# A change to a kernel

A Trainium2 kernel in Tile. Each change is traced through the code before it is run; then its result is given, and at the end why.

## The inputs

From the reference program:

~~~python
kernel_name = 'mk_prb_d1_jaxref_r4_c800f6'
_drawn_inputs = setup_inputs
def setup_inputs(seed: int=0):
    np.random.seed(seed)
    _w = jnp.asarray
    def _L0_attn_setup():
        import jax, jax.numpy as jnp
        import numpy as np
        B, S, D = (2, 512, 256)
        N_HEADS, N_KV_HEADS = (16, 4)
        HEAD_DIM = D // N_HEADS
        KV_GROUPS = N_HEADS // N_KV_HEADS
        ROPE_BASE = 10000.0
        def _apply_rope(t, cos, sin):
            t1, t2 = jnp.split(t, 2, axis=-1)
            return jnp.concatenate([t1 * cos - t2 * sin, t1 * sin + t2 * cos], axis=-1)
        key = jax.random.key(seed)
        ks = jax.random.split(key, 5)
        s = 0.02
        return {'x': jax.random.normal(ks[0], (B, S, D), dtype=jnp.float32), 'wq': jax.random.normal(ks[1], (D, D), dtype=jnp.float32) * s, 'wk': jax.random.normal(ks[2], (D, N_KV_HEADS * HEAD_DIM), dtype=jnp.float32) * s, 'wv': jax.random.normal(ks[3], (D, N_KV_HEADS * HEAD_DIM), dtype=jnp.float32) * s, 'wo': jax.random.normal(ks[4], (D, D), dtype=jnp.float32) * s}
    _L0_attn_in = _L0_attn_setup()
    def _L0_ffn_setup():
        import jax, jax.numpy as jnp
        import numpy as np
        B, N, D = (4, 512, 256)
        SPARSITY = 0.01
        key = jax.random.key(seed)
        k1, k2, k3 = jax.random.split(key, 3)
        x = jax.random.normal(k1, (B, N, D), dtype=jnp.float32)
        spatial = jax.random.normal(k2, (D, D), dtype=jnp.float32) * 0.02
        freq = jnp.fft.fft(spatial, axis=-1)
        k = int(D * SPARSITY)
        mag = jnp.abs(freq)
        kth = jax.lax.top_k(mag, k)[0][:, -1:]
        w_sparse = jnp.where(mag >= kth, freq, 0.0 + 0j)
        bias = jax.random.normal(k3, (D,), dtype=jnp.float32) * 0.01
        return {'x': x, 'w_freq_real': jnp.real(w_sparse).astype(jnp.float32), 'w_freq_imag': jnp.imag(w_sparse).astype(jnp.float32), 'bias': bias}
    _L0_ffn_in = _L0_ffn_setup()
    _d = {'L0_attn_x': _L0_attn_in['x'], 'L0_attn_wq': _L0_attn_in['wq'], 'L0_attn_wk': _L0_attn_in['wk'], 'L0_attn_wv': _L0_attn_in['wv'], 'L0_attn_wo': _L0_attn_in['wo'], 'L0_ffn_w_freq_real': _L0_ffn_in['w_freq_real'], 'L0_ffn_w_freq_imag': _L0_ffn_in['w_freq_imag'], 'L0_ffn_bias': _L0_ffn_in['bias']}
    _x0 = _d['L0_attn_x']
    _d['L0_attn_x'] = jax.random.normal(jax.random.fold_in(jax.random.key(seed), 1), (2, 2048, 256), dtype=_x0.dtype)
    del _x0
    return _d
def setup_inputs(seed=0):
    import zlib
    import numpy as np
    out = dict(_drawn_inputs(seed))
    spreads = {}
    factors = {'L0_attn_wq': 8.0,
     'L0_attn_wk': 8.0,
     'L0_attn_wv': 8.0,
     'L0_attn_wo': 8.0,
     'L0_ffn_bias': 27.383}
    for name, (base, spread) in spreads.items():
        noise = np.random.default_rng([zlib.crc32(name.encode()), seed]).standard_normal(out[name].shape)
        drawn = base * np.exp(spread * noise) if base else spread * noise
        out[name] = jnp.asarray(drawn.astype(out[name].dtype))
    for name, factor in factors.items():
        out[name] = (out[name] * factor).astype(out[name].dtype)
    return out
~~~

## The kernel

This version passes the check below. Parts that the changes do not touch are left out, as marked.

~~~python
from contextlib import ExitStack
import numpy as np
import concourse.bass as bass
import concourse.tile as tile
from concourse import mybir
from concourse.masks import make_identity
from concourse._compat import with_exitstack
F32 = mybir.dt.float32
BF16 = mybir.dt.bfloat16
AF = mybir.ActivationFunctionType
ALU = mybir.AluOpType
AX = mybir.AxisListType
PSUM = bass.MemoryType.PSUM
P = 128
EPS = 1e-5
NEG = -1e30
@with_exitstack
def tile_attn_plus_spectral_ffn(
    ctx: ExitStack,
    tc: tile.TileContext,
    x: bass.AP,
    wq: bass.AP,
# ... lines 23 to 31 left out
):
    nc = tc.nc
    _, S, D = x.shape
    B = x.shape[0]
    DH = 16
    HALF = DH // 2
    NKV = wk.shape[1] // DH
    NH = D // DH
    NG = NH // NKV
    KVD = NKV * DH
    QD = 32
    SB = 512
    NI = SB // P
    NJ = S // SB
    NK = D // P
    SCALE = DH ** -0.5
    NC = NK + 1
    HP = P // 2
    QPART = "hmlhmhm"
    KPART = "hhhmmll"
    KC = DH * len(QPART)
    KA = KC + 3
    ES = 8
    blocks = [(b, j) for j in range(NJ) for b in range(B)]
    NB = len(blocks)
    at_block = {bj: n for n, bj in enumerate(blocks)}
    const = ctx.enter_context(tc.tile_pool(name="const", bufs=1))
    work = ctx.enter_context(tc.tile_pool(name="work", bufs=1))
    dram = ctx.enter_context(tc.tile_pool(name="dram", bufs=2, space=bass.MemoryType.DRAM))
    ps_st = ctx.enter_context(tc.tile_pool(name="ps_st", bufs=3, space=PSUM))
    ps_s = ctx.enter_context(tc.tile_pool(name="ps_s", bufs=2, space=PSUM))
    ps_av = ctx.enter_context(tc.tile_pool(name="ps_av", bufs=1, space=PSUM))
    clock = {e: 0.0 for e in ("pe", "dve", "act", "pool", "sp")}
    LATE = {"pe": 0.2, "dve": 0.12, "act": 0.15, "pool": 0.12}
    there = {}
    ring, used = {}, {}
    def slots(tag, size):
        ring[tag], used[tag] = size, 0
        for k in range(-size, 0):
            there[tag, k] = 0.0
    def take_slot(tag):
        used[tag] += 1
        return used[tag] - 1
    def slot(tag, more=0):
        return tag, used[tag] + more - ring[tag]
    def ready(needs):
        if any(k not in there for k in needs):
            return None
        return max((there[k] for k in needs), default=0.0)
    def use(eng, us, needs=(), gives=()):
        clock[eng] = max(clock[eng], ready(needs)) + us
        for k in gives:
            there[k] = clock[eng] + LATE[eng]
    LANES = 8
    moved, lane = {}, {}
    def send(eng, kb, needs, gives, late=0.1):
        mine = lane.setdefault(eng == "pool", [0.0] * LANES)
        clock[eng] = max(clock[eng], mine[0])
        clock[eng] = max(clock[eng], ready(needs)) + (0.75 if eng == "pool" else 0.62)
        moved[eng] = max(moved.get(eng, 0.0), clock[eng] + 1.5) + 0.008 * kb
        mine.append(moved[eng] + 0.1)
        mine.pop(0)
        for k in gives:
            there[k] = moved[eng] + late
    for tag, size in (
        ("st", 3), ("s", 2), ("av", 1), ("es", ES), ("raw", 3), ("sw", 3), ("xt", 2), ("xnT", 3),
        ("qst", 8), ("inv", 2), ("attT", 2), ("avs", 3), ("xr", 3), ("part", 3), ("den", 2),
    ):
        slots(tag, size)
    def bank(name, dt=F32):
        return ps_st.tile([P, SB * 4 // mybir.dt.size(dt)], dt, tag="st", name=name)
    def through_bank(us, needs, eng, eng_us, gives, eng_needs=()):
        k = take_slot("st")
        use("pe", us, (*needs, ("st", k - ring["st"])), [("ps", k)])
        use(eng, eng_us, (("ps", k), *eng_needs), [("st", k), *gives])
    order = ctx.enter_context(tc.manual_schedule())
    def product(to, lhsT, rhs, start, stop):
        for q in range(0, P, QD):
            nc.tensor.matmul(
                to[q : q + QD], lhsT[:, q : q + QD], rhs, start=start, stop=stop
            )
    def block_rows(n):
        b, j = blocks[n]
        return x[b, j * SB : (j + 1) * SB, :].rearrange("(i p) d -> p i d", p=P)
    xt = {}
    def load_x(n):
        send("sp", 512, [slot("xt")], [("xt", "in", n)])
        take_slot("xt")
        xt[n] = work.tile([P, NI, D], F32, tag="xt", bufs=2, name=f"xt{n}")
        nc.sync.dma_start(out=xt[n], in_=block_rows(n))
    take_slot("qst"), take_slot("qst")
    load_x(0)
    wkv_sb = work.tile([P, NK, 2, KVD], F32, tag="qst", bufs=8, name="wkv_sb")
    nc.scalar.dma_start(out=wkv_sb[:, :, 0, :], in_=wk.rearrange("(c p) n -> p c n", p=P))
    wq_sb = work.tile([P, NK, D], F32, tag="qst", bufs=8, name="wq_sb")
    nc.scalar.dma_start(out=wq_sb, in_=wq.rearrange("(c p) n -> p c n", p=P))
    nc.scalar.dma_start(out=wkv_sb[:, :, 1, :], in_=wv.rearrange("(c p) n -> p c n", p=P))
    trig = const.tile([P, S // P, 3, HALF], F32, name="trig")
# ... lines 130 to 132 left out
    ident = const.tile([P, P], F32, name="ident")
    make_identity(nc, ident)
    neg_half = const.tile([P, NI], F32, name="neg_half")
    nc.gpsimd.memset(neg_half, -0.5)
    ident_h = const.tile([P, P], BF16, name="ident_h")
    nc.vector.tensor_copy(ident_h, ident)
    mask = const.tile([P, P], BF16, name="mask")
    nc.gpsimd.memset(mask, 0.0)
    nc.gpsimd.affine_select(
        out=mask, in_=mask, pattern=[[-1, P]], compare_op=ALU.is_ge, fill=NEG, base=0,
        channel_multiplier=1,
    )
    mask_t = const.tile([P, P], BF16, name="mask_t")
# ... lines 146 to 148 left out
        channel_multiplier=-1,
    )
    swap = const.tile([P, P], F32, name="swap")
# ... lines 152 to 157 left out
    wo_sb = const.tile([P, NK, D], F32, name="wo_sb")
    bias_sb = const.tile([P, D], F32, name="bias_sb")
    def load_late():
        for name, src, tag, bufs in (
            ("wre", w_re, "inv", 2), ("dc", dft[0], "inv", 2),
            ("wim", w_im, "attT", 2), ("ds", dft[1], "avs", 3),
        ):
            take_slot(tag)
            spec[name] = work.tile([P, NK, D], F32, tag=tag, bufs=bufs, name=name)
            nc.gpsimd.dma_start(out=spec[name], in_=src.rearrange("(c p) n -> p c n", p=P))
            send("pool", 256, (), ["spec"])
        nc.gpsimd.dma_start(out=wo_sb, in_=wo.rearrange("(c p) n -> p c n", p=P))
        nc.gpsimd.dma_start(out=bias_sb, in_=bias.partition_broadcast(P))
    rstd, shift, mv = {}, {}, {}
    def row_stats(n, i):
        if i == 0:
            mv[n] = work.tile([P, NI, 2], F32, tag="mv", bufs=2, name=f"mv{n}")
        st = work.tile([P, 6], F32, tag="bn", bufs=3, name=f"bn{n}_{i}")
        nc.vector.bn_stats(st, xt[n][:, i, :])
        nc.vector.bn_aggr(mv[n][:, i, :], st)
        use("dve", 0.53, [("xt", "in", n)], [("mv", n)])
    def row_power(n):
        rstd[n] = work.tile([P, NI], F32, tag="rs", bufs=2, name=f"rs{n}")
        nc.gpsimd.tensor_scalar(rstd[n], mv[n][:, :, 1], EPS, None, ALU.add)
        nc.gpsimd.tensor_tensor(rstd[n], rstd[n], neg_half, ALU.pow)
        use("pool", 1.35, [("mv", n)], [("rs", n)])
    def row_shift(n):
        shift[n] = work.tile([P, NI], F32, tag="sh", bufs=2, name=f"sh{n}")
        nc.vector.scalar_tensor_tensor(
            shift[n], mv[n][:, :, 0], -1.0, rstd[n], ALU.mult, ALU.mult
        )
        use("dve", 0.2, [("rs", n)], [("sh", n)])
    wp = const.tile([P, NK, NC, P], F32, name="wp")
# ... lines 191 to 205 left out
    def rotary_table(j):
        ex = []
        def expand():
            at = []
            for a in range(2):
                ex.append(work.tile([P, NI, P], F32, tag="raw", bufs=3, name=f"trx{j}_{a}"))
                at.append(slot("raw"))
                take_slot("raw")
            for f in range(2):
                for a, e, k in ((0, 0, 0), (0, 1, 0), (1, 0, 2), (1, 1, 1)):
                    cols = f * HP + e * QD
                    wide = (
                        trig[:, j * NI : (j + 1) * NI, k, :]
                        .unsqueeze(3)
                        .to_broadcast([P, NI, HALF, NKV])
                    )
                    nc.vector.tensor_reduce(
                        ex[a][:, :, cols : cols + QD].rearrange("p i (d h) -> p i d h", h=NKV),
                        wide.unsqueeze(4), AX.X, ALU.max,
                    )
            use("dve", 1.15, at, [("trx", j)])
            there["trx slots", j] = used["raw"]
        def turn(a):
            if a == 0:
                cs[j] = work.tile([P, 2, SB], F32, tag="cs", bufs=2, name=f"cs{j}")
            ps = bank(f"ps_tr{j}_{a}")
            for i in range(NI):
                nc.tensor.transpose(ps[:, i * P : (i + 1) * P], ex[a][:, i, :], ident)
            nc.scalar.copy(cs[j][:, a, :], ps)
            through_bank(0.47, [("trx", j)], "act", 0.48, [("cs", j, a)])
            there["raw", there["trx slots", j] - 2 + a] = clock["pe"]
        return expand, turn
    mff = const.tile([P, NK, D], F32, name="mff")
    def spectral_matrix():
        wre, wim, dc, ds_ = (spec[k] for k in ("wre", "wim", "dc", "ds"))
        neg_s = work.tile([P, NK, D], F32, tag="xr", bufs=3, name="neg_s")
        at_ = work.tile([P, NK, D], F32, tag="xr", bufs=3, name="at_")
        et_ = work.tile([P, NK, D], F32, tag="xr", bufs=3, name="et_")
        nc.scalar.mul(neg_s, ds_, -1.0)
        use("act", 0.48, ["spec"], ["neg_s"])
        first_xr = used["xr"]
        for _ in range(3):
            take_slot("xr")
        pieces = []
        def left(o, name, dst, parts):
            cols = slice(o * P, (o + 1) * P)
            ps = bank(f"ps_ff{o}")[:, :D]
            for a, (w, f) in enumerate(parts):
                for c in range(NK):
                    product(
                        ps, w[:, c, cols], f[:, c, :],
                        start=(a == 0 and c == 0), stop=(a == 1 and c == NK - 1),
                    )
            nc.scalar.mul(dst[:, o, :], ps, 1.0 / D)
            through_bank(1.87, ["neg_s"], "act", 0.29, [("left", o, name)])
        def right(r):
            cols = slice(r * P, (r + 1) * P)
            ps = bank(f"ps_mff{r}")[:, :D]
            for a, (w, f) in enumerate(((at_, dc), (et_, neg_s))):
                for c in range(NK):
                    product(
                        ps, w[:, c, cols], f[:, c, :],
                        start=(a == 0 and c == 0), stop=(a == 1 and c == NK - 1),
                    )
            nc.scalar.copy(mff[:, r, :], ps)
            lefts = [("left", o, name) for o in range(NK) for name in ("at", "et")]
            through_bank(1.87, lefts, "act", 0.29, [("mff", r)])
            if r == NK - 1:
                for tag, k in (
                    ("inv", 0), ("inv", 1), ("attT", 0), ("avs", 0),
                    ("xr", first_xr), ("xr", first_xr + 1), ("xr", first_xr + 2),
                ):
                    there[tag, k] = clock["pe"]
# ... lines 279 to 282 left out
        for r in range(NK):
            pieces.append((lefts, lambda r=r: right(r)))
        return pieces
    xnT, va, kst, qst = {}, {}, {}, {}
    def ones(n):
        e, eng, us = (nc.vector, "dve", 2.7) if n == 0 else (nc.gpsimd, "pool", 2.5)
        va[n] = const.tile([P, NI, NKV, QD], F32, tag=f"va{n}", name=f"va{n}")
        e.memset(va[n], 1.0)
        kst[n] = const.tile([P, NKV, SB], BF16, tag=f"kst{n}", name=f"kst{n}")
        for h in range(NKV):
            e.memset(kst[n][96:P, h, :], 1.0)
        use(eng, us, (), [("ones", n)])
    def project(n):
        b, j = blocks[n]
        e, eng = (nc.vector, "dve") if n == 0 else (nc.gpsimd, "pool")
        MULT, SUB, CAST, NORM = (0.72, 0.72, 0.46, 0.33) if n == 0 else (1.23, 1.13, 0.63, 0.53)
        raw, sw, swp, part, ra, at = {}, {}, {}, {}, {}, {}
        sends = []
        streams.append(sends)
        def later(out, in_, kb, needs, gives):
            def go():
                nc.sync.dma_start(out=out, in_=in_)
                send("sp", kb, needs, gives)
            sends.append((-1, -1, "sp", needs, [], go))
        def norm(i):
            e.tensor_scalar(
                xt[n][:, i, :], xt[n][:, i, :], rstd[n][:, i : i + 1], shift[n][:, i : i + 1],
                ALU.mult, ALU.add,
            )
            use(eng, NORM, [("sh", n)], [("xn", n, i)])
        def transpose_x(c):
            if c == 0:
                xnT[n] = work.tile([P, NK, SB], F32, tag="xnT", bufs=3, name=f"xnT{n}")
                take_slot("xnT")
            ps = bank(f"ps_x{n}_{c}")
            for i in range(NI):
                nc.tensor.transpose(
                    ps[:, i * P : (i + 1) * P], xt[n][:, i, c * P : (c + 1) * P], ident
                )
            nc.scalar.copy(xnT[n][:, c, :], ps)
            through_bank(0.47, [("xn", n, i) for i in range(NI)], "act", 0.48, [("xnT", n, c)])
            if c == NK - 1:
                there["xt", n] = clock["pe"]
        def features(c):
            ps = bank(f"ps_q{n}_{c}")
            for k in range(NK):
                product(
                    ps, wp[:, k, c, :], xnT[n][:, k, :], start=(k == 0), stop=(k == NK - 1)
                )
            raw[c] = work.tile([P, SB], F32, tag="raw", bufs=3, name=f"raw{n}_{c}")
            at[c] = take_slot("raw")
            nc.scalar.copy(raw[c], ps)
            through_bank(
                1.83, ["wp", *(("xnT", n, k) for k in range(NK))], "act", 0.48, [("raw", "in", n, c)],
                [("raw", at[c] - ring["raw"])],
            )
            if n >= 2:
                other_half(c)
        def rows(c):
            return HP if c == NK else P
        def other_half(c):
            sw[c] = work.tile([P, SB], F32, tag="sw", bufs=3, name=f"sw{n}_{c}")
            at[c, "sw"] = take_slot("sw")
            free = ("sw", at[c, "sw"] - ring["sw"])
            if n < 2:
                ps = bank(f"ps_sw{n}_{c}")
                product(ps, swap, raw[c], start=True, stop=True)
                if n == 0:
                    swp[c] = ps
                    at[c, "st"] = take_slot("st")
                    use(
                        "pe", 0.95, [("raw", "in", n, c), ("st", at[c, "st"] - ring["st"])],
                        [("sw", "in", n, c)],
                    )
                else:
                    nc.scalar.copy(sw[c], ps)
                    through_bank(
                        0.95, [("raw", "in", n, c)], "act", 0.48, [("sw", "in", n, c)], [free]
                    )
                return
            for base in range(0, rows(c), HP):
                one, two = slice(base, base + QD), slice(base + QD, base + HP)
                last = [("sw", "in", n, c)] if base + HP == rows(c) else []
                needs = [("raw", "in", n, c), free]
                later(sw[c][one, :], raw[c][two, :], 64, needs, [])
                later(sw[c][two, :], raw[c][one, :], 64, needs, last)
        def proj_v():
            ps = bank(f"ps_v{n}")
            pv = ps[:, : NI * KVD].rearrange("p (i n) -> p i n", i=NI)
            for i in range(NI):
                nc.tensor.transpose(
                    pv[:, i, :], raw[NK][HP:P, i * P : (i + 1) * P], ident[HP:P, HP:P]
                )
            nc.scalar.copy(va[n][:, :, :, 0:DH], pv.rearrange("p i (h d) -> p i h d", d=DH))
            through_bank(
                0.35, [("raw", "in", n, NK), ("ones", n)], "act", 0.28, [("va", n)]
            )
        turn = []
        def direct(c, f):
            return c == NK or (n == 0 and c == 0 and f == 0)
        def stack(c, a_part, f):
            src = part[c][f * HP : (f + 1) * HP, "hml".index(a_part), :]
            for a in range(len(QPART)):
                if (KPART if c == NK else QPART)[a] == a_part:
                    to = kst[n] if c == NK else qst[n, 2 * c + f]
                    gives = []
                    if a == len(QPART) - 1 if c == NK else a_part == "l":
                        gives = [("kst", n) if c == NK else ("stk", n, 2 * c + f)]
                        gives += [("part", at[c, "part"])] * (c == NK)
                    needs = [("part", "in", n, c, a_part)]
                    later(to[a * DH : (a + 1) * DH, :, :], src, 64, needs, gives)
        def stack_runs(c, units):
            runs = {}
            for f in units:
                g = 2 * c + f
                runs[g] = dram.tile([3, HP, SB], BF16, tag="run", bufs=4, name=f"run{n}_{g}")
                later(
                    runs[g].rearrange("a r s -> r a s"), part[c][f * HP : (f + 1) * HP, :, :],
                    192, [("part", "in", n, c, "l")],
                    [("run", n, g)] + [("part", at[c, "part"])] * (f == 1),
                )
            for g, run in runs.items():
                rows = run.rearrange("a (d h) s -> (a d) (h s)", h=NKV)
                for lo, hi in ((0, 3), (3, 5), (5, 7)):
                    later(
# ... lines 408 to 410 left out
        def rotate(c, k):
            r = rows(c)
            if k == 0:
                ra[c] = work.tile([P, SB], F32, tag=f"ra{min(n, 1)}", bufs=1, name=f"ra{n}_{c}")
# ... lines 415 to 426 left out
        def split(c, k):
            r = rows(c)
            if k == 0:
                if c < NK:
                    for g in (2 * c, 2 * c + 1):
                        qst[n, g] = work.tile(
# ... lines 433 to 435 left out
                part[c] = work.tile([P, 3, SB], BF16, tag="part", bufs=3, name=f"part{n}_{c}")
# ... lines 437 to 441 left out
            elif k == 1:
                ra[c] = work.tile([P, SB], F32, tag=f"ra{min(n, 1)}", bufs=1, name=f"rb{n}_{c}")
# ... lines 444 to 484 left out
    def maxima(n, g):
# ... lines 486 to 488 left out
        def row_max(i, k, pr):
            wd = SB if k < j else (i + 1) * P
            ps, k_s = [], []
            def head(e):
                if e == 0:
                    k_s.append(take_slot("s"))
                    if not slots_done:
                        t["mx"] = work.tile(
# ... lines 497 to 499 left out
                    ps.append(
                        ps_s.tile([P, 2, SB], F32, tag="s", name=f"sm{n}_{g}_{i}_{k}_{pr}")
# ... lines 502 to 523 left out
                if e == 1:
                    nc.vector.tensor_reduce(
                        t["mx"][:, i, 2 * pr : 2 * pr + 2, k], ps[0][:, :, :wd], AX.X, ALU.max
                    )
                    use("dve", 0.07 + 2 * wd / 960, [("pair", k_s[0])], [("s", k_s[0])])
            needs = [("stk", n, g), ("kst", at_block[b, k])]
            return lambda: head(0), lambda: head(1), 2 * wd + 150, needs
        def parts():
            top = t["mx"][:, :, :, : j + 1]
            pair = [
                work.tile([P, NI, NKV, 2], F32, tag=f"nm{a}", bufs=2, name=f"nm{a}_{n}_{g}")
                for a in range(2)
            ]
            t["np"] = work.tile([P, NI, 3, NKV], BF16, tag="np", bufs=2, name=f"np{n}_{g}")
            def reduce(to, of, op, negate):
                with nc.allow_low_precision(reason="bf16 parts of a float32 value"):
                    nc.vector.tensor_reduce(to, of, AX.X, op, negate=negate)
            h, m, l = (t["np"][:, :, a, :] for a in range(3))
            reduce(pair[0][:, :, :, 0], top, ALU.max, True)
            reduce(h, top, ALU.max, True)
            reduce(pair[0][:, :, :, 1], h.unsqueeze(3), ALU.add, True)
            reduce(m, pair[0], ALU.add, False)
            reduce(pair[1][:, :, :, 0], pair[0], ALU.add, False)
            reduce(pair[1][:, :, :, 1], m.unsqueeze(3), ALU.add, True)
            reduce(l, pair[1], ALU.add, False)
            use("dve", 1.35, (), [("np", n, g)])
        def spread():
            ps = bank(f"ps_m{n}_{g}", BF16)
            for i in range(NI):
                nc.tensor.transpose(
                    ps[0 : 3 * NKV, i * P : (i + 1) * P],
                    t["np"][:, i, :, :].rearrange("p a h -> p (a h)"),
                    ident_h,
                )
            mt = work.tile([3 * NKV, SB], BF16, tag="mt", bufs=2, name=f"mt{n}_{g}")
            nc.scalar.copy(mt, ps[0 : 3 * NKV, :SB])
            nc.scalar.dma_start(out=qst[n, g][KC:KA, :, :], in_=mt)
            through_bank(0.25, [("np", n, g)], "act", 0.59, [("mt", "out", n, g)])
            send("act", 12, [("mt", "out", n, g)], [("mt", n, g)])
        for i in range(NI):
            for k in range(j + 1):
                for pr in range(NKV // 2):
                    slots.append(row_max(i, k, pr))
        return slots, parts, spread
    es, av, es_slot = {}, {}, {}
    wide = {}
    def scores(u, t, h):
        n, g = units[u]
        b, j = blocks[n]
        kb = kst[at_block[b, t // NI]]
        kc = (t % NI) * P
        lo = max(0, t - j * NI) * P
        pr, e = divmod(h, 2)
        if e == 0:
            es[u, t, pr] = work.tile([P, 2, SB], F32, tag="es", bufs=ES, name=f"es{u}_{t}_{pr}")
            es_slot[u, t, pr] = take_slot("es")
            wide[pr] = None
            if all_rows_done():
                wide[pr] = ps_s.tile([P, 2, SB], F32, tag="s", name=f"sp{u}_{t}_{pr}")
                wide["slot", pr] = take_slot("s")
        if wide[pr] is None:
            ps = ps_st.tile([P, SB], F32, tag="st", name=f"st{u}_{t}_{h}")
        else:
            ps = wide[pr][:, e, :]
        keys, rows = kb[0:KA, h, kc : kc + P], qst[n, g][0:KA, h, :]
        wd = SB - lo
        pe_us = (wd + 32 * (lo > 0 or t == 0 == j)) * 4.28e-4
        needs = [("mt", n, g), ("kst", at_block[b, t // NI])]
        free = [("es", es_slot[u, t, pr] - ES)]
        if wide[pr] is None:
            through_bank(
                pe_us, needs, "act", 0.06 + wd * 8.4e-4, [("es", u, t, pr)], free
            )
        else:
            k = wide["slot", pr]
            use("pe", pe_us, [*needs, ("s", k - ring["s"])], [("pair", k)])
            if e == 1:
                use("act", 0.06 + 2 * wd * 8.4e-4, [("pair", k), *free],
                    [("s", k), ("es", u, t, pr)])
        diagonal = t >= j * NI
        if diagonal and j == 0:
            for q in range(0, P, QD):
                to, at = ps[q : q + QD, :], lo + q
                nc.tensor.matmul(
                    to[:, lo : at + QD], ident_h[:, q : q + QD], mask_t[:, : q + QD],
                    start=True, stop=True, skip_group_check=True,
                )
                nc.tensor.matmul(
                    to[:, at:], keys[:, q : q + QD], rows[:, at:],
                    start=False, stop=True, skip_group_check=True,
                )
        else:
            product(ps[:, lo:], keys, rows[:, lo:], True, True)
        if wide[pr] is None:
            nc.scalar.activation(es[u, t, pr][:, e, lo:], ps[:, lo:], AF.Exp, scale=SCALE)
        elif e == 1:
            nc.scalar.activation(
                es[u, t, pr][:, :, lo:], wide[pr][:, :, lo:], AF.Exp, scale=SCALE
            )
        if diagonal and j > 0 and e == 1:
            nc.gpsimd.affine_select(
                out=es[u, t, pr][:, :, lo : lo + P], in_=es[u, t, pr][:, :, lo : lo + P],
                pattern=[[0, 2], [1, P]], compare_op=ALU.is_ge, fill=0.0, base=0,
                channel_multiplier=-1,
            )
            use("pool", 0.38, [("es", u, t, pr)], [("es", u, t, pr)])
    def values_need(u, t):
        n, g = units[u]
        b, j = blocks[n]
        return [
            ("es", u, t, 0), ("es", u, t, 1), ("va", at_block[b, t // NI]), ("av", u - 1),
            *[("avs", u - 2)] * (t == (j + 1) * NI - 1),
        ]
    def values(u, t):
# ... lines 638 to 640 left out
        if t == 0:
            av[u] = ps_av.tile([P, SB], F32, tag="av", name=f"av{u}")
            take_slot("av")
        lo = max(0, t - j * NI) * P
        last = u == len(units) - 1
        use(
            "pe", (SB - lo) * 1.68e-3 + 0.01, values_need(u, t),
            [("es", es_slot[u, t, pr]) for pr in range(2)]
            + [("values", u, t - j * NI) if last else ("values", u)],
        )
        for h in range(NKV):
            nc.tensor.matmul(
                av[u][QD * h : QD * (h + 1), lo:],
                va[at_block[b, t // NI]][:, t % NI, h, :],
                es[u, t, h // 2][:, h % 2, lo:],
                start=(t == 0), stop=(t >= j * NI if last else t == nt - 1),
                skip_group_check=last,
            )
        if last and t >= j * NI:
            take_part(u, t - j * NI)
    att, attT, avs = {}, {}, {}
    def take(u):
        avs[u] = work.tile([P, SB], F32, tag="avs", bufs=3, name=f"avs{u}")
        nc.scalar.copy(avs[u], av[u])
        take_slot("avs")
        use("act", 0.47, [("values", u), ("avs", u - 2)], [("av", u), ("avs", "in", u)])
    def take_part(u, i):
        if i == 0:
            avs[u] = work.tile([P, SB], F32, tag="avs", bufs=3, name=f"avs{u}")
            take_slot("avs")
        cols = slice(i * P, (i + 1) * P)
        nc.scalar.copy(avs[u][:, cols], av[u][:, cols])
        use("act", 0.2, [("values", u, i), ("avs", u - 2)], [("avs", "in", u, i)])
    res, den, inv = {}, {}, {}
    def put(u):
        n, g = units[u]
        c, f = divmod(g, 2)
        if f == 0:
            res[n, c] = dram.tile([2, P, SB], F32, tag="res", bufs=3, name=f"res{n}_{c}")
        nc.gpsimd.dma_start(out=res[n, c][f], in_=avs[u])
        send("pool", 256, [("avs", "in", u)], [("res", u), ("avs", u + 1)], 1.0)
    def gather(n, c):
        needs = [("res", NG * n + 2 * c + f) for f in range(2)]
        heads = res[n, c].rearrange("f (h d) s -> (f h) d s", d=QD)
        den[n, c] = work.tile([2 * NI * NKV, P], F32, tag="den", bufs=2, name=f"den{n}_{c}")
        take_slot("den")
        nc.gpsimd.dma_start(out=den[n, c], in_=heads[:, DH, :])
        send("pool", 20, needs, [("den", "in", n, c)], 1.5)
        if c == 0:
            attT[n] = work.tile([P, NK, SB], F32, tag="attT", bufs=2, name=f"attT{n}")
            take_slot("attT")
        nc.gpsimd.dma_start(out=attT[n][:, c, :], in_=heads[:, 0:DH, :])
        send("pool", 256, needs, [("attT", "raw", n, c)], 1.5)
    def invert(n, c):
        nc.vector.reciprocal(den[n, c], den[n, c])
        use("dve", 0.9, [("den", "in", n, c)], [("inv", "of", n, c)])
    def widen(n, c):
        sums = dram.tile([2 * NKV, SB], F32, tag="sums", bufs=2, name=f"sums{n}_{c}")
        nc.gpsimd.dma_start(out=sums, in_=den[n, c])
        send("pool", 20, [("inv", "of", n, c)], [("sums", n, c), ("den", NK * n + c)])
        inv[n, c] = work.tile([P, SB], F32, tag="inv", bufs=2, name=f"inv{n}_{c}")
        take_slot("inv")
        nc.gpsimd.dma_start(out=inv[n, c], in_=sums.unsqueeze(1).to_broadcast([2 * NKV, DH, SB]))
        send("pool", 256, [("sums", n, c)], [("inv", "in", n, c)], 1.5)
    def scale(n, c):
        nc.gpsimd.tensor_tensor(attT[n][:, c, :], attT[n][:, c, :], inv[n, c], ALU.mult)
        use(
            "pool", 1.23, [("inv", "in", n, c), ("attT", "raw", n, c)],
            [("attT", "in", n, c), ("inv", NK * n + c + 2)],
        )
    def divide(u):
        n, g = units[u]
        if g == 2:
            att[n] = work.tile([P, NI, 2, NKV, DH], F32, tag="att", bufs=1, name=f"att{n}")
        ps = bank(f"ps_a{u}").rearrange("p (i h e) -> p i h e", i=NI, h=NKV)
        for i in range(NI):
            nc.tensor.transpose(
                ps[:, i, :, :].rearrange("p h e -> p (h e)"), avs[u][:, i * P : (i + 1) * P], ident
            )
        rc = work.tile([P, NI, NKV], F32, tag="rc", bufs=2, name=f"rc{u}")
        nc.vector.reciprocal(rc, ps[:, :, :, DH])
        nc.vector.tensor_tensor(
            att[n][:, :, g - 2], ps[:, :, :, 0:DH],
            rc.unsqueeze(3).to_broadcast([P, NI, NKV, DH]), ALU.mult,
        )
        through_bank(0.46, [("avs", "in", u)], "dve", 0.64, [("att", "in", n, g)])
        there["avs", u + 1] = clock["pe"]
    def divide_part(u, i):
        n, g = units[u]
        ps = bank(f"ps_a{u}_{i}")[:, 0:P]
        nc.tensor.transpose(ps, avs[u][:, i * P : (i + 1) * P], ident)
        heads = ps.rearrange("p (h e) -> p h e", h=NKV)
        rc = work.tile([P, NKV], F32, tag="rcp", bufs=2, name=f"rc{u}_{i}")
        nc.vector.reciprocal(rc, heads[:, :, DH])
        nc.vector.tensor_tensor(
            att[n][:, i, g - 2], heads[:, :, 0:DH],
            rc.unsqueeze(2).to_broadcast([P, NKV, DH]), ALU.mult,
        )
        through_bank(0.12, [("avs", "in", u, i)], "dve", 0.3, [("att", "in", n, g, i)])
    def turn_back(n, c, i):
        ps = bank(f"ps_t{n}_{c}_{i}")[:, 0:P]
        nc.tensor.transpose(ps, att[n][:, i].rearrange("p g h e -> p (g h e)"), ident)
        nc.scalar.copy(attT[n][:, c, i * P : (i + 1) * P], ps)
        needs = [("att", "in", n, 2 * c), ("att", "in", n, 2 * c + 1, i)]
        through_bank(0.12, needs, "act", 0.2, [("attT", "in", n, c, i)])
    xr, xr_slot = {}, {}
    def residual(n, r):
        b, j = blocks[n]
        xr[n, r] = work.tile([P, 2, D], F32, tag="xr", bufs=3, name=f"xr{n}_{r}")
        send("sp", 256, [slot("xr")], [("xr", "in", n, r)])
        xr_slot[n, r] = take_slot("xr")
        at = j * SB + 2 * r * P
        nc.sync.dma_start(
            out=xr[n, r], in_=x[b, at : at + 2 * P, :].rearrange("(i p) d -> p i d", p=P)
        )
    def add_bias(n, r):
        nc.gpsimd.tensor_tensor(
            xr[n, r], xr[n, r], bias_sb.unsqueeze(1).to_broadcast([P, 2, D]), ALU.add
        )
        use("pool", 1.23, [("xr", "in", n, r)], [("xr", "bias", n, r)])
    def output_needs(n, i, terms):
        return [("xr", "bias", n, i // 2), ("mff", NK - 1)] + [
            ("attT", "in", n, a - NK, *[i] * (n == NB - 1 and a == 2 * NK - 1))
            for a in terms if a >= NK
        ]
    def output(n, i, terms):
        b, j = blocks[n]
        r, e = divmod(i, 2)
        po = bank(f"po{n}_{i}_{terms[0]}")[:, :D]
        cols = slice(i * P, (i + 1) * P)
        pairs = [(xnT[n][:, c, cols], mff[:, c, :]) for c in range(NK)]
        if NK in terms or NK + 1 in terms:
            pairs += [(attT[n][:, c, cols], wo_sb[:, c, :]) for c in range(NK)]
        for a in terms:
            product(po, *pairs[a], start=(a == terms[0]), stop=(a == terms[-1]))
        nc.vector.tensor_tensor(xr[n, r][:, e, :], po, xr[n, r][:, e, :], ALU.add)
        needs = output_needs(n, i, terms)
        through_bank(0.43 * len(terms), needs, "dve", 0.34, [("out", n, i)])
        if terms[-1] == 2 * NK - 1 and i == NI - 1:
            there["xnT", n] = there["attT", n + 1] = clock["pe"]
        if terms[-1] == 2 * NK - 1 and n == NB - 1:
            send("sp", 128, [("out", n, i)], ())
            at = j * SB + i * P
            nc.sync.dma_start(out=out[b, at : at + P, :], in_=xr[n, r][:, e, :])
        elif terms[-1] == 2 * NK - 1 and e == 1:
            send("sp", 256, [("out", n, i)], [("xr", xr_slot[n, r])])
            at = j * SB + 2 * r * P
            nc.sync.dma_start(
                out=out[b, at : at + 2 * P, :].rearrange("(i p) d -> p i d", p=P), in_=xr[n, r]
            )
    AHEAD = (3, 5, 5, 5)
    RATE = (1.4, 1.2, 1.12, 1.1)
    WINDOW = 6
    steps = [(u, t) for u, (n, g) in enumerate(units) for t in range((blocks[n][1] + 1) * NI)]
    first = {}
    for at, (u, t) in enumerate(steps):
        first.setdefault(u, at)
    first[len(units)] = len(steps)
    NS = len(steps)
    made = [maxima(n, g) for n, g in units]
    a_list, a_from, a_cols = [], [], [0]
    for u, (tiles, parts, spread) in enumerate(made):
        a_from.append(len(a_list))
        for k, (one, two, cols, needs) in enumerate(tiles):
            a_list.append((one, two, needs, parts if k == len(tiles) - 1 else None))
            a_cols.append(a_cols[-1] + cols)
    a_from.append(len(a_list))
    need = [0.0] * (NS + 2)
    for u in range(len(units)):
        at = max(0, first[u] - AHEAD[blocks[units[u][0]][1]])
        need[at] = max(need[at], a_cols[a_from[u + 1]])
    need[0] = max(need[0], a_cols[a_from[1] + 5])
    for at in range(NS - 1, -1, -1):
# ... lines 814 to 818 left out
    for at in range(NS + 2):
# ... lines 820 to 822 left out
    streams = []
    def stream(pieces, since=-1, by=-1):
        streams.append([(since, by, *p) for p in pieces])
        return streams[-1]
    K, Q0, Q1 = NK, 0, 1
    NEVER = 10**6
    idle = bank("idle")
    k = take_slot("st")
    for _ in range(48):
        nc.tensor.transpose(idle[:, 0:P], ident, ident)
    use("pe", 9.0, (), [("st", k)])
    clock["dve"], clock["act"], clock["pool"] = 1.8, 3.7, 1.8
    ones(0)
    for i in range(NI):
# ... lines 837 to 841 left out
    def chain(n, starts, late=0):
        norms, pe, rot = project(n)
        eng = norms[0][0]
        stats = [("dve", [("xt", "in", n)], [], lambda i=i: row_stats(n, i)) for i in range(NI)]
        stats.append(("pool", [("mv", n)], [], lambda: row_power(n)))
        stats.append(("dve", [("rs", n)], [], lambda: row_shift(n)))
        s = starts
        if n > 1:
            stream([("sp", [], ["xt"], lambda: load_x(n))], s["load"], s["load"])
        if n:
            stream([("pool", [], [], lambda: ones(n))], s["ones"], s["stats"])
            stream(stats, s["stats"], s["stats"] + late + 1)
        out_pe = streams.append([]) or streams[-1]
        for k, p in enumerate(pe):
            at = s["pe"] + (k // 2 if n > 1 else 0)
# ... lines 857 to 864 left out
    def table(j, since):
        expand, turn = rotary_table(j)
        last = [("cs used", at_block[B - 1, j - 2])] if j >= 2 else []
        stream(
            [("dve", last, ["raw", "raw2"], expand)]
            + [("pe", [("trx", j)], ["st"], lambda a=a: turn(a)) for a in range(2)],
            since, since + 3,
        )
# ... lines 873 to 877 left out
    def spectral():
        for needs, piece in spectral_matrix():
            spectral_pieces.append((-1, 8, "pe", needs, ["st"], piece))
    spectral_pieces = stream([("act", ["spec"], [], spectral)], -1, 8)
    for n in range(2, NB):
        at = next(k for k, d in enumerate(due) if d >= a_from[NG * n])
# ... lines 884 to 939 left out
    def all_rows_done():
        return a_done == len(a_list)
    half = False
    SECOND = {"qst2": ("qst", 1), "raw2": ("raw", 1)}
    def wants(needs, rings):
        return [*needs, *(slot(*SECOND.get(tag, (tag, 0))) for tag in rings)]
    def start_of(eng, needs, rings=()):
        t = ready(wants(needs, rings))
        return None if t is None else max(t, clock[eng])
# ... lines 949 to 1055 left out
_INS = [
# ... lines 1057 to 1059 left out
def _rope_table(s, half):
    freq = np.float32(1.0) / np.float32(10000.0) ** (
        np.arange(half, dtype=np.float32) / np.float32(half)
    )
    ang = (np.arange(s, dtype=np.float32)[:, None] * freq[None, :]).astype(np.float64)
    t = np.stack([np.cos(ang), np.sin(ang), -np.sin(ang)], axis=1).astype(np.float32)
    return np.ascontiguousarray(t.reshape(s // P, P, 3 * half).transpose(1, 0, 2)).reshape(P, -1)
def _dft_table(d):
    k = np.outer(np.arange(d), np.arange(d)) % d
    ang = 2.0 * np.pi * k / d
    return np.stack([np.cos(ang), np.sin(ang)]).astype(np.float32)
def kernel(**inputs):
# ... lines 1072 to 1075 left out
    def give(name, a):
        a = np.ascontiguousarray(a)
        arrays[name] = a
        args.append(nc.dram_tensor(name, a.shape, mybir.dt.from_np(a.dtype), kind="ExternalInput").ap())
# ... lines 1080 to 1084 left out
    args.append(nc.dram_tensor("out_0_dram", (b, s, d), F32, kind="ExternalOutput").ap())
# ... lines 1086 to 1090 left out
~~~

## The check

Each version is built for the chip and then run in the instruction-level simulator with its race detector on. The run must end, and the outputs must be finite and agree with the reference within bounds. A version can fail by a data race, a semaphore race, a deadlock, NaN or inf, wrong values, a read of memory that it has not written, or a refusal by the build. The simulator fills memory that was never written with NaN and refuses most reads of bytes that still belong to an earlier tile. Tile gives a tile its slot at its first write; tiles of one tag take their slots in the order in which the code first writes them, while other ready work may be reordered; a deadlock over slots is found when the kernel is built.

## Change 1, to the kernel above

~~~diff
--- before.py
+++ after.py
@@ -58,7 +58,7 @@
     const = ctx.enter_context(tc.tile_pool(name="const", bufs=1))
     work = ctx.enter_context(tc.tile_pool(name="work", bufs=1))
     dram = ctx.enter_context(tc.tile_pool(name="dram", bufs=2, space=bass.MemoryType.DRAM))
-    ps_st = ctx.enter_context(tc.tile_pool(name="ps_st", bufs=3, space=PSUM))
+    ps_st = ctx.enter_context(tc.tile_pool(name="ps_st", bufs=1, space=PSUM))
     ps_s = ctx.enter_context(tc.tile_pool(name="ps_s", bufs=2, space=PSUM))
     ps_av = ctx.enter_context(tc.tile_pool(name="ps_av", bufs=1, space=PSUM))
     clock = {e: 0.0 for e in ("pe", "dve", "act", "pool", "sp")}
@@ -98,8 +98,10 @@
         ("qst", 8), ("inv", 2), ("attT", 2), ("avs", 3), ("xr", 3), ("part", 3), ("den", 2),
     ):
         slots(tag, size)
-    def bank(name, dt=F32):
-        return ps_st.tile([P, SB * 4 // mybir.dt.size(dt)], dt, tag="st", name=name)
+    banks = ps_st.tile([P, ring["st"], SB], F32, tag="st", name="banks")
+    def bank(dt=F32):
+        one = banks[:, used["st"] % ring["st"], :]
+        return one if dt == F32 else one.bitcast(dt)
     def through_bank(us, needs, eng, eng_us, gives, eng_needs=()):
         k = take_slot("st")
         use("pe", us, (*needs, ("st", k - ring["st"])), [("ps", k)])
@@ -110,6 +112,9 @@
             nc.tensor.matmul(
                 to[q : q + QD], lhsT[:, q : q + QD], rhs, start=start, stop=stop
             )
+    def keys_of(e, q, at=0):
+        at += P - QD - q if e else q
+        return slice(at, at + QD)
     def block_rows(n):
         b, j = blocks[n]
         return x[b, j * SB : (j + 1) * SB, :].rearrange("(i p) d -> p i d", p=P)
@@ -228,7 +233,7 @@
         def turn(a):
             if a == 0:
                 cs[j] = work.tile([P, 2, SB], F32, tag="cs", bufs=2, name=f"cs{j}")
-            ps = bank(f"ps_tr{j}_{a}")
+            ps = bank()
             for i in range(NI):
                 nc.tensor.transpose(ps[:, i * P : (i + 1) * P], ex[a][:, i, :], ident)
             nc.scalar.copy(cs[j][:, a, :], ps)
@@ -249,7 +254,7 @@
         pieces = []
         def left(o, name, dst, parts):
             cols = slice(o * P, (o + 1) * P)
-            ps = bank(f"ps_ff{o}")[:, :D]
+            ps = bank()[:, :D]
             for a, (w, f) in enumerate(parts):
                 for c in range(NK):
                     product(
@@ -260,7 +265,7 @@
             through_bank(1.87, ["neg_s"], "act", 0.29, [("left", o, name)])
         def right(r):
             cols = slice(r * P, (r + 1) * P)
-            ps = bank(f"ps_mff{r}")[:, :D]
+            ps = bank()[:, :D]
             for a, (w, f) in enumerate(((at_, dc), (et_, neg_s))):
                 for c in range(NK):
                     product(
@@ -314,7 +319,7 @@
             if c == 0:
                 xnT[n] = work.tile([P, NK, SB], F32, tag="xnT", bufs=3, name=f"xnT{n}")
                 take_slot("xnT")
-            ps = bank(f"ps_x{n}_{c}")
+            ps = bank()
             for i in range(NI):
                 nc.tensor.transpose(
                     ps[:, i * P : (i + 1) * P], xt[n][:, i, c * P : (c + 1) * P], ident
@@ -324,7 +329,7 @@
             if c == NK - 1:
                 there["xt", n] = clock["pe"]
         def features(c):
-            ps = bank(f"ps_q{n}_{c}")
+            ps = bank()
             for k in range(NK):
                 product(
                     ps, wp[:, k, c, :], xnT[n][:, k, :], start=(k == 0), stop=(k == NK - 1)
@@ -345,7 +350,7 @@
             at[c, "sw"] = take_slot("sw")
             free = ("sw", at[c, "sw"] - ring["sw"])
             if n < 2:
-                ps = bank(f"ps_sw{n}_{c}")
+                ps = bank()
                 product(ps, swap, raw[c], start=True, stop=True)
                 if n == 0:
                     swp[c] = ps
@@ -367,13 +372,18 @@
                 later(sw[c][one, :], raw[c][two, :], 64, needs, [])
                 later(sw[c][two, :], raw[c][one, :], 64, needs, last)
         def proj_v():
-            ps = bank(f"ps_v{n}")
-            pv = ps[:, : NI * KVD].rearrange("p (i n) -> p i n", i=NI)
+            ps = bank()
+            pv = ps[:, : NI * KVD].rearrange("p (i h d) -> p i h d", i=NI, d=DH)
+            unit = ident[HP:P, HP:P].rearrange("p (h d) -> p h d", d=DH)
             for i in range(NI):
-                nc.tensor.transpose(
-                    pv[:, i, :], raw[NK][HP:P, i * P : (i + 1) * P], ident[HP:P, HP:P]
-                )
-            nc.scalar.copy(va[n][:, :, :, 0:DH], pv.rearrange("p i (h d) -> p i h d", d=DH))
+                for e in range(2):
+                    for q in range(0, P, QD):
+                        nc.tensor.matmul(
+                            pv[q : q + QD, i, e:NKV:2, :],
+                            raw[NK][HP:P, keys_of(e, q, i * P)], unit[:, e:NKV:2, :],
+                            start=True, stop=True,
+                        )
+            nc.scalar.copy(va[n][:, :, :, 0:DH], pv)
             through_bank(
                 0.35, [("raw", "in", n, NK), ("ones", n)], "act", 0.28, [("va", n)]
             )
@@ -548,7 +558,7 @@
             reduce(l, pair[1], ALU.add, False)
             use("dve", 1.35, (), [("np", n, g)])
         def spread():
-            ps = bank(f"ps_m{n}_{g}", BF16)
+            ps = bank(BF16)
             for i in range(NI):
                 nc.tensor.transpose(
                     ps[0 : 3 * NKV, i * P : (i + 1) * P],
@@ -582,12 +592,14 @@
                 wide[pr] = ps_s.tile([P, 2, SB], F32, tag="s", name=f"sp{u}_{t}_{pr}")
                 wide["slot", pr] = take_slot("s")
         if wide[pr] is None:
-            ps = ps_st.tile([P, SB], F32, tag="st", name=f"st{u}_{t}_{h}")
+            ps = bank()
         else:
             ps = wide[pr][:, e, :]
         keys, rows = kb[0:KA, h, kc : kc + P], qst[n, g][0:KA, h, :]
         wd = SB - lo
-        pe_us = (wd + 32 * (lo > 0 or t == 0 == j)) * 4.28e-4
+        diagonal = t >= j * NI
+        apart = diagonal and j > 0 and wide[pr] is None
+        pe_us = (wd + 32 * (diagonal and j == 0) - 48 * apart) * 4.28e-4
         needs = [("mt", n, g), ("kst", at_block[b, t // NI])]
         free = [("es", es_slot[u, t, pr] - ES)]
         if wide[pr] is None:
@@ -600,33 +612,36 @@
             if e == 1:
                 use("act", 0.06 + 2 * wd * 8.4e-4, [("pair", k), *free],
                     [("s", k), ("es", u, t, pr)])
-        diagonal = t >= j * NI
-        if diagonal and j == 0:
-            for q in range(0, P, QD):
-                to, at = ps[q : q + QD, :], lo + q
+        for q in range(P - QD, -1, -QD) if e else range(0, P, QD):
+            first_key = P - QD - q if e else q
+            to, at, some = ps[q : q + QD, :], lo + first_key, keys_of(e, q)
+            if diagonal and j == 0:
                 nc.tensor.matmul(
-                    to[:, lo : at + QD], ident_h[:, q : q + QD], mask_t[:, : q + QD],
-                    start=True, stop=True, skip_group_check=True,
+                    to[:, lo : at + QD], ident_h[:, some],
+                    mask_t[:, : first_key + QD], start=True, stop=True, skip_group_check=True,
                 )
                 nc.tensor.matmul(
-                    to[:, at:], keys[:, q : q + QD], rows[:, at:],
-                    start=False, stop=True, skip_group_check=True,
+                    to[:, at:], keys[:, some], rows[:, at:], start=False, stop=True, skip_group_check=True,
                 )
-        else:
-            product(ps[:, lo:], keys, rows[:, lo:], True, True)
+            else:
+                at = at if apart else lo
+                nc.tensor.matmul(to[:, at:], keys[:, some], rows[:, at:], start=True, stop=True)
         if wide[pr] is None:
             nc.scalar.activation(es[u, t, pr][:, e, lo:], ps[:, lo:], AF.Exp, scale=SCALE)
         elif e == 1:
             nc.scalar.activation(
                 es[u, t, pr][:, :, lo:], wide[pr][:, :, lo:], AF.Exp, scale=SCALE
             )
-        if diagonal and j > 0 and e == 1:
-            nc.gpsimd.affine_select(
-                out=es[u, t, pr][:, :, lo : lo + P], in_=es[u, t, pr][:, :, lo : lo + P],
-                pattern=[[0, 2], [1, P]], compare_op=ALU.is_ge, fill=0.0, base=0,
-                channel_multiplier=-1,
-            )
-            use("pool", 0.38, [("es", u, t, pr)], [("es", u, t, pr)])
+        for a in [e] if wide[pr] is None else range(2 * e):
+            for q in (range(0, P, QD) if a else [0]) if diagonal and j > 0 else ():
+                keys_from = P - QD - q if a else 0
+                many = QD if a else P
+                some = es[u, t, pr][q : q + many, a, lo : lo + keys_from + many]
+                nc.gpsimd.affine_select(
+                    out=some, in_=some, pattern=[[1, keys_from + many]], compare_op=ALU.is_ge,
+                    fill=0.0, base=-keys_from, channel_multiplier=-1,
+                )
+                use("pool", 0.2 if a else 0.3, [("es", u, t, pr)], [("es", u, t, pr)] * (a == 1))
     def values_need(u, t):
         n, g = units[u]
         b, j = blocks[n]
@@ -712,7 +727,7 @@
         n, g = units[u]
         if g == 2:
             att[n] = work.tile([P, NI, 2, NKV, DH], F32, tag="att", bufs=1, name=f"att{n}")
-        ps = bank(f"ps_a{u}").rearrange("p (i h e) -> p i h e", i=NI, h=NKV)
+        ps = bank().rearrange("p (i h e) -> p i h e", i=NI, h=NKV)
         for i in range(NI):
             nc.tensor.transpose(
                 ps[:, i, :, :].rearrange("p h e -> p (h e)"), avs[u][:, i * P : (i + 1) * P], ident
@@ -727,7 +742,7 @@
         there["avs", u + 1] = clock["pe"]
     def divide_part(u, i):
         n, g = units[u]
-        ps = bank(f"ps_a{u}_{i}")[:, 0:P]
+        ps = bank()[:, 0:P]
         nc.tensor.transpose(ps, avs[u][:, i * P : (i + 1) * P], ident)
         heads = ps.rearrange("p (h e) -> p h e", h=NKV)
         rc = work.tile([P, NKV], F32, tag="rcp", bufs=2, name=f"rc{u}_{i}")
@@ -738,7 +753,7 @@
         )
         through_bank(0.12, [("avs", "in", u, i)], "dve", 0.3, [("att", "in", n, g, i)])
     def turn_back(n, c, i):
-        ps = bank(f"ps_t{n}_{c}_{i}")[:, 0:P]
+        ps = bank()[:, 0:P]
         nc.tensor.transpose(ps, att[n][:, i].rearrange("p g h e -> p (g h e)"), ident)
         nc.scalar.copy(attT[n][:, c, i * P : (i + 1) * P], ps)
         needs = [("att", "in", n, 2 * c), ("att", "in", n, 2 * c + 1, i)]
@@ -766,7 +781,7 @@
     def output(n, i, terms):
         b, j = blocks[n]
         r, e = divmod(i, 2)
-        po = bank(f"po{n}_{i}_{terms[0]}")[:, :D]
+        po = bank()[:, :D]
         cols = slice(i * P, (i + 1) * P)
         pairs = [(xnT[n][:, c, cols], mff[:, c, :]) for c in range(NK)]
         if NK in terms or NK + 1 in terms:
@@ -826,7 +841,7 @@
         return streams[-1]
     K, Q0, Q1 = NK, 0, 1
     NEVER = 10**6
-    idle = bank("idle")
+    idle = bank()
     k = take_slot("st")
     for _ in range(48):
         nc.tensor.transpose(idle[:, 0:P], ident, ident)
~~~

### Trace

1. Hunks in order.
   - `ps_st` goes from `bufs=3` to `bufs=1`.
   - One tile `banks` `[P, 3, SB]` F32 replaces the `st` tiles, and `bank(dt)` picks `used["st"] % ring["st"]`.
   - `keys_of(e, q, at)` is new.
   - The calls in `turn`, `left`, `right`, `transpose_x`, `features`, `other_half`, `spread`, `divide`, `divide_part`, `turn_back`, `output` and `idle` lose their names.
   - `proj_v` uses matmuls in place of transposes and writes `pv` by key block.
   - `scores` takes its bank from `bank()`, orders the key blocks by `e`, skips columns when `apart`, and splits `affine_select`.

2. PSUM space. `banks` is 3 × 512 × 4 = 6144 bytes per partition, so three banks. `ps_s` has two slots of 4096 bytes, four banks, and `ps_av` has one. The total is 8 banks of 2 KiB, the whole of PSUM and the same as three `st` slots. Each `banks[:, k, :]` starts on a bank boundary, so no matmul crosses a bank.

3. Does `bank()` choose the slot that `through_bank` then accounts for? In `features`, `bank()` reads `used["st"]`, and the next `take_slot("st")` is inside the same function's `through_bank`. `other_half` with n = 0 calls `bank()`, then `product`, then `take_slot("st")`. `idle` takes slot 0 directly after its `bank()`. `scores` calls `bank()` and then `through_bank` before another bank can be picked. Slots 0, 1, 2, 3 map to banks 0, 1, 2, 0, and `("st", k - ring["st"])` names the same previous user. No printed site calls `bank()` twice before a take.

4. The old ring held a tile until its release. Could the single tile be overwritten before a late reader? The long-lived case is `swp[c] = ps` at n = 0, read in `rotate` (partly left out). A fourth user calls `use("pe", ...)` with `("st", k - 3)`. If that key is missing, `ready` returns None and `max(clock[eng], None)` raises in Python. An emission ahead of the reader cannot pass silently, provided the key is given where the reader is emitted, which is not printed. All other printed users emit their reader in the same function.

5. Ordering on hardware within one tile. The next matmul into a bank overlaps what ScalarE or VectorE read there, and Tile tracks write-after-read on the tile and also serialises two engines on one bank inside a tensor. The PSUM page of the Trainium skill gives bank × quadrant as the collision unit. Different banks of `banks` are not in collision, and the same bank is ordered.

6. Row tiles. `proj_v` contracts over partitions 64 to 127, while other users contract from partition 0. Two TensorE writes from different row tiles of one tiling mode into one bank × quadrant are not ordered by queue alone. The previous user's bank was evacuated by an engine read, and the new write waits for that read. The next user waits for `nc.scalar.copy(va...)`, which waits for all 32 matmuls. Only `idle` has no reader, and it uses full rows; 48 transposes precede two other banks' users. The suspicion closes on those reads.

7. `proj_v` by numbers. For i = 0, e = 0, q = 0, `keys_of` gives 0:32, lhsT is `[64, 32]` and rhs `unit[:, 0:4:2, :]` is `[64, 2, 16]`, so the output is `[32, 2, 16]`. For e = 1, q = 0, `at` = 96 and keys 96:128 land on partitions 0 to 31. For i = 3, e = 1, q = 96, the keys are 384:416 on partitions 96 to 127. Both operands start at partition 64 and the output starts at q, so the tile position agrees with them. Each `start=True` clears bits, not data, and no later matmul accumulates. All 64 columns on 128 partitions are written before the copy.

8. Does `scores` use the same permutation? For odd h, e = 1 and q runs 96, 64, 32, 0 with `keys_of(1, q)` = 96 − q onward. Partition block 0 holds keys 96 to 127, as in `va` for odd heads. `values` pairs `va[..., h, :]` with `es[..., h % 2, ...]`, so the contraction matches key for key. Even heads are unpermuted in both. The ones columns do not depend on the key.

9. Diagonal at j = 0. With e = 1, q = 96: `first_key` = 0, the mask covers columns lo to lo+32, and the keys follow from lo. With q = 0: `first_key` = 96, `ident_h[:, 96:128]` selects rows 96 to 127 of `mask_t[:, :128]`, the output is 128 columns, and the keys start at lo+96. Bits are set only on mask columns, so the following `start=False` adds there and overwrites further right. Columns left of `at` keep the mask.

10. Diagonal at j > 0 with `apart`. Quadrant q writes only `to[:, at:]`, yet `nc.scalar.activation(... ps[:, lo:])` reads from lo. For e = 0, q = 96, 96 columns are old bank content. Is it unwritten memory? Blocks of j = 0 come first, and `transpose_x` and `features` write all 512 columns on all partitions, rotating over the three banks many times. The bytes belong to the same tile `banks`, so they are not another tile's.

11. Can that old content become inf through Exp with SCALE 0.25? A value above about 355 is needed. Candidates are projections (about 2.6 standard deviation), differences of scores from the maximum, `NEG`, `avs` transposes with row sums, and packed bf16 pairs from `spread`. With wq and wk scaled by 8, scaled scores have a deviation near 6.5, so the softmax is peaked and row sums stay far below 355. `NEG` gives 0.

12. Is all of it replaced? For a = 0 one select over `[0:P, lo:lo+P]` keeps c ≥ p, and stale columns c < q are filled. For a = 1, q = 0: keys_from = 96, width 128, condition c − 96 − p ≥ 0. This fills every stale column c < 96. For q = 96: width 32, c ≥ p. This takes p counted from the slice's first partition, as the AP defines it; the Trainium skill does not say. Fill replaces rather than multiplies, so even a large value vanishes.

13. The wide case. `apart` is false, so `at = lo` and all columns are written. `range(2 * e)` is empty at e = 0 and covers both halves after the joint activation at e = 1. The non-wide case handles `[e]` after its own activation. GpSimd touches only SBUF here, and `values` waits on these writes through tile tracking.

14. `one.bitcast(dt)` gives `[P, 1024]` bf16 over the 2 KiB bank. `spread` writes 512 elements in aligned pairs on 12 partitions and reads the same 512.

15. Weighing. The riskiest new access is the activation over unwritten-this-time columns. It is closed by earlier full writes to `banks` and by the `affine_select` whose range contains every skipped column. Residual risk lies in partition numbering in the sliced select and in the 64 × 32 matmul tile. No fault is established, so a pass is forecast.

Verdict before the run: it passes the check (chance of passing: 77 in 100).

### Result

The version passed the check.

## Why change 1 passed

A near version read memory that it had not written, or went out of bounds:

~~~text
RuntimeError: Attempt to read data for psum tensor st8_4_0_4504 (id: 307) accessed memory that's potentially conflicting with
  - st8_3_2_4458 (line 585, id: 302)
~~~

From that version to this one (the hunks that bear on the fault; 14 others are left out):

~~~diff
--- before.py
+++ after.py
@@ -59,5 +59,5 @@
     work = ctx.enter_context(tc.tile_pool(name="work", bufs=1))
     dram = ctx.enter_context(tc.tile_pool(name="dram", bufs=2, space=bass.MemoryType.DRAM))
-    ps_st = ctx.enter_context(tc.tile_pool(name="ps_st", bufs=3, space=PSUM))
+    ps_st = ctx.enter_context(tc.tile_pool(name="ps_st", bufs=1, space=PSUM))
     ps_s = ctx.enter_context(tc.tile_pool(name="ps_s", bufs=2, space=PSUM))
     ps_av = ctx.enter_context(tc.tile_pool(name="ps_av", bufs=1, space=PSUM))
@@ -99,6 +99,8 @@
     ):
         slots(tag, size)
-    def bank(name, dt=F32):
-        return ps_st.tile([P, SB * 4 // mybir.dt.size(dt)], dt, tag="st", name=name)
+    banks = ps_st.tile([P, ring["st"], SB], F32, tag="st", name="banks")
+    def bank(dt=F32):
+        one = banks[:, used["st"] % ring["st"], :]
+        return one if dt == F32 else one.bitcast(dt)
     def through_bank(us, needs, eng, eng_us, gives, eng_needs=()):
         k = take_slot("st")
@@ -583,10 +593,12 @@
                 wide["slot", pr] = take_slot("s")
         if wide[pr] is None:
-            ps = ps_st.tile([P, SB], F32, tag="st", name=f"st{u}_{t}_{h}")
+            ps = bank()
         else:
             ps = wide[pr][:, e, :]
         keys, rows = kb[0:KA, h, kc : kc + P], qst[n, g][0:KA, h, :]
         wd = SB - lo
-        pe_us = (wd + 32 * (lo > 0 or t == 0 == j)) * 4.28e-4
+        diagonal = t >= j * NI
+        apart = diagonal and j > 0 and wide[pr] is None
+        pe_us = (wd + 32 * (diagonal and j == 0) - 48 * apart) * 4.28e-4
         needs = [("mt", n, g), ("kst", at_block[b, t // NI])]
         free = [("es", es_slot[u, t, pr] - ES)]
@@ -601,21 +613,18 @@
                 use("act", 0.06 + 2 * wd * 8.4e-4, [("pair", k), *free],
                     [("s", k), ("es", u, t, pr)])
-        diagonal = t >= j * NI
-        if diagonal and j == 0:
-            for q in range(0, P, QD):
-                to, at = ps[q : q + QD, :], lo + q
+        for q in range(P - QD, -1, -QD) if e else range(0, P, QD):
+            first_key = P - QD - q if e else q
+            to, at, some = ps[q : q + QD, :], lo + first_key, keys_of(e, q)
+            if diagonal and j == 0:
                 nc.tensor.matmul(
-                    to[:, lo : at + QD], ident_h[:, q : q + QD], mask_t[:, : q + QD],
-                    start=True, stop=True, skip_group_check=True,
+                    to[:, lo : at + QD], ident_h[:, some],
+                    mask_t[:, : first_key + QD], start=True, stop=True, skip_group_check=True,
                 )
                 nc.tensor.matmul(
-                    to[:, at:], keys[:, q : q + QD], rows[:, at:],
-                    start=False, stop=True, skip_group_check=True,
+                    to[:, at:], keys[:, some], rows[:, at:], start=False, stop=True, skip_group_check=True,
                 )
-        elif diagonal:
-            for q in range(0, P, QD):
-                nc.tensor.matmul(ps[q : q + QD, lo + q :], keys[:, q : q + QD], rows[:, lo + q :], start=True, stop=True)
-        else:
-            product(ps[:, lo:], keys, rows[:, lo:], True, True)
+            else:
+                at = at if apart else lo
+                nc.tensor.matmul(to[:, at:], keys[:, some], rows[:, at:], start=True, stop=True)
         if wide[pr] is None:
             nc.scalar.activation(es[u, t, pr][:, e, lo:], ps[:, lo:], AF.Exp, scale=SCALE)
@@ -624,11 +633,14 @@
                 es[u, t, pr][:, :, lo:], wide[pr][:, :, lo:], AF.Exp, scale=SCALE
             )
-        if diagonal and j > 0 and e == 1:
-            nc.gpsimd.affine_select(
-                out=es[u, t, pr][:, :, lo : lo + P], in_=es[u, t, pr][:, :, lo : lo + P],
-                pattern=[[0, 2], [1, P]], compare_op=ALU.is_ge, fill=0.0, base=0,
-                channel_multiplier=-1,
-            )
-            use("pool", 0.38, [("es", u, t, pr)], [("es", u, t, pr)])
+        for a in [e] if wide[pr] is None else range(2 * e):
+            for q in (range(0, P, QD) if a else [0]) if diagonal and j > 0 else ():
+                keys_from = P - QD - q if a else 0
+                many = QD if a else P
+                some = es[u, t, pr][q : q + many, a, lo : lo + keys_from + many]
+                nc.gpsimd.affine_select(
+                    out=some, in_=some, pattern=[[1, keys_from + many]], compare_op=ALU.is_ge,
+                    fill=0.0, base=-keys_from, channel_multiplier=-1,
+                )
+                use("pool", 0.2 if a else 0.3, [("es", u, t, pr)], [("es", u, t, pr)] * (a == 1))
     def values_need(u, t):
         n, g = units[u]
~~~

The weak place is `nc.scalar.activation(es[u, t, pr][:, e, lo:], ps[:, lo:], AF.Exp, scale=SCALE)`: when `apart` holds, each 32-partition block is written only from `at`, so with `lo` = 0 and e = 0 the block at q = 96 has 96 columns that this step did not write.

Where `wide[pr]` is None, the near version wrote, for every head, the staircase that the passing version keeps for even heads, `ps[q : q + QD, lo + q :]`, into a fresh `ps_st` tile of a three-slot ring. Its message names the tile being read, `st8_4_0_4504`, by its name a diagonal step (u = 8, t = 4, h = 0), and the earlier tile `st8_3_2_4458`: the unwritten corner still belonged to that tile.

The passing version replaces the ring by one tile, `banks = ps_st.tile([P, ring["st"], SB], F32, tag="st", name="banks")`, and `bank()` returns views of it. The corner then holds older bytes of the same tile, whose banks had been written in full earlier, by `transpose_x` and `features` among others. The ownership rule is the check's own.

Values stay right because `affine_select` replaces every skipped position by 0.0 after the exponential. For a = 1, q = 0 the width is 128 and columns below 96 are filled; for a = 0 every c < p is filled.

The trace in hindsight. Steps 10 and 12 decided it: same tile, earlier full writes, then the fill.

Step 7 is false in "All 64 columns on 128 partitions are written before the copy": `ps[:, : NI * KVD]` is 4 × 64 = 256 columns, 64 for each i, and the loops cover all 256.

Step 11 rested on a guess about old bank values, though its threshold recounts: 88.7 / 0.25 is about 355. Step 4 rested on `rotate`, and step 8 on `values`, both partly left out.

Step 5 is too wide in "The next matmul into a bank overlaps what ScalarE or VectorE read there": `output` reads only the first 256 columns of its bank, and a `scores` matmul with `lo` = 256 or 384 would not touch them. The order in such a case rests on the same-bank rule that step 5 also names.

The result settles, for the simulator only, step 15's doubts on partition numbering in the sliced select and on the 64 × 32 matmul. The Pool cores count from the operand's start partition, which agrees with step 12. No chip run is shown.

To carry over. When a change skips matmul columns that a later activation still reads, check which tile owns the stale PSUM bytes and whether they were ever written, then check that the later fill covers every skipped column for each partition block.
